# A change to a kernel

A Trainium2 kernel in raw Bass. Each change is traced through the code before it is run; then its result is given, and at the end why.

## The inputs

From the reference program:

~~~python
kernel_name = 'mk_gnn_ffn_d2_gnn_r16_70a71f'
~~~

The reference program's inputs, by name, type and shape:

~~~text
x: float32 [6250, 256]
src: int32 [100000]
dst: int32 [100000]
edge_attr_64: float32 [100000, 64]
L0_gnn_u: float32 [64, 128]
L0_gnn_W1: float32 [448, 512]
L0_gnn_b1: float32 [512]
L0_gnn_W2: float32 [512, 256]
L0_gnn_b2: float32 [256]
L0_ffn_Wr: float32 [256, 8]
L0_ffn_br: float32 [8]
L0_ffn_W1: float32 [8, 256, 512]
L0_ffn_b1: float32 [8, 512]
L0_ffn_W2: float32 [8, 512, 256]
L0_ffn_b2: float32 [8, 256]
L0_ffn_gamma: float32 [256]
L0_ffn_beta: float32 [256]
L1_gnn_W: float32 [256, 256]
L1_ffn_gate_w: float32 [256, 8]
L1_ffn_gate_b: float32 [8]
L1_ffn_w1: float32 [8, 256, 1024]
L1_ffn_b1: float32 [8, 1024]
L1_ffn_w2: float32 [8, 1024, 256]
L1_ffn_b2: float32 [8, 256]
~~~

## The kernel

This version passes the check below. Parts that the changes do not touch are left out, as marked.

~~~python
import concourse.bass as bass
from concourse import mybir
from contextlib import ExitStack
NODES, EDGES, D, DE, DG = 6250, 100000, 256, 64, 128
P = 125
T, ET = NODES // P, EDGES // P
GT = 2
G, N = T // GT, GT * P
EB = 10
B = ET // EB
K = 5
HID0, HID1, HID2 = 512, 512, 1024
E, CAP = 8, 977
SLOTS = 1000
ST = SLOTS // P
DC = DE + 1
HB = B // 2
# ... lines 18 to 24 stand in the diff
PROB, MEAN, RSTD, TOKEN = range(D, D + 4)
XW = D + 4
EPS = 1e-5
FMAX = 3.4028234663852886e38
class Steps:
    def __init__(self, sem=None):
        self.sem, self.base, self.k = sem, 0, 0
    def up(self):
        self.k += 1
        return 1
    def value(self):
        return self.base + self.k
def in_turns(eng, steps, body, total, head, tail, unit, first=0):
    per = 0
    for g in range(first, first + head):
        had = steps.value()
        body(g)
        per = steps.value() - had
    start = steps.value()
    with eng.Fori((first + head) // unit, (total - tail) // unit) as i:
        for s in range(unit):
            g = i * unit + s
            steps.base, steps.k = start + (g - first - head) * per, 0
            body(g, s)
            assert steps.k == per
    steps.base, steps.k = start + (total - tail - first - head) * per, 0
    for g in range(total - tail, total):
        body(g)
def uses(g, s, each):
    return g * (each // 2) + (each - s * (each // 2))
def build(nc, a, out):
# ... lines 56 to 58 left out
    with ctx:
        def sb(name, shape, dt=f32):
            return ctx.enter_context(nc.sbuf_tensor(name, shape, dt))
        def sem(name):
            return ctx.enter_context(nc.semaphore(name))
# ... lines 64 to 67 left out
        def dram(name, rows, cols):
            return nc.dram_tensor(name, (rows, cols), f32, kind="Internal").ap()
        edge_sum = [dram(f"edge_sum{k}", NODES + P, DC) for k in range(K)]
        node_sum = [dram(f"node_sum{k}", NODES + P, D) for k in range(K)]
        hid_x = nc.dram_tensor("hid_x", (G, 128, 4 * N), f32, kind="Internal").ap()
        h_rows = dram("h_rows", NODES, D)
        slot_x = dram("slot_x", E * SLOTS + NODES, XW)
        x_area = area("x", [128, T * D])
        x = x_area[0:P, :].rearrange("p (t d) -> p t d", t=T)
        big = area("big", [128, T * XW])
        mid = area("mid", [128, 10240])
        hT = area("hT", [128, 2, 8, N])
# ... lines 80 to 83 left out
        xTg = area("xTg", [128, 2, 2, N])
        aT = sb("aT", [DE, 2, N])
# ... lines 86 to 92 left out
        before = sb("before", [P, P])
# ... lines 94 to 147 left out
        gb = sb("gb", [P, E])
        b1E = sb("b1E", [128, 2, 8])
        b2E = sb("b2E", [P, 2, D])
        ps = ctx.enter_context(nc.psum_tensor("ps", [128, 8, 512], f32))
        def cut(area, rows, at, size):
            return area[0:rows, at:at + size], at + size
        rowb, o = cut(big, P, 0, 2 * EB * P)
        S, o = cut(big, P, o, 2 * EB * P)
        SL, o = cut(big, P, o, EB * P)
        va, o = cut(big, P, o, 2 * EB * DC)
        ma, o = cut(big, P, o, 2 * EB * DC)
        oh, o = cut(big, P, o, 2 * EB * (P + T))
        SL = SL.rearrange("p (t q) -> p t q", t=EB)
        rowb = rowb.bitcast(i32).rearrange("p (s t q) -> p s t q", s=2, t=EB)
        S = S.rearrange("p (s t q) -> p s t q", s=2, t=EB)
        va = va.rearrange("p (s t d) -> p s t d", s=2, t=EB)
        ma = ma.rearrange("p (s t d) -> p s t d", s=2, t=EB)
        oh = oh.bitcast(bf16)
        ohl = oh[:, 0:4 * EB * P].rearrange("p (s t q) -> p s t q", s=2, t=2 * EB)
        ohh = oh[:, 4 * EB * P:4 * EB * (P + T)].rearrange("p (s t q) -> p s t q", s=2, t=2 * EB)
        hi, lo = mid[0:P, 0:ET], mid[0:P, ET:2 * ET]
        hl_i = mid[0:P, 2 * ET:3 * ET].bitcast(i32)
        hl_w = mid[0:P, 3 * ET:4 * ET]
        raw_i = mid[0:100, 4 * ET:4 * ET + 2000].bitcast(i32).rearrange("t (k c p) -> t k c p", k=2, c=8)
        raw_f = hT[0:100, 1, :, :].rearrange("t c n -> t (c n)").rearrange("t (k c p) -> t k c p", k=2, c=8)
        w_at = mid[0:P, 1600:1600 + MB * EB]
        t_at = mid[0:P, 2450:2450 + MB * EB]
        step_i = mid[0:P, 3300:3300 + MB * EB]
        step_ii = hits_i = mid[0:P, 8400:8400 + MB * EB].bitcast(i32)
        sel = mid[0:100, 4150:4150 + 4 * MB * EB].rearrange("t (k q) -> t k q", k=4)
# ... lines 178 to 184 stand in the diff
        wA1x = mid[:, 7386:7386 + 2 * HID0].rearrange("p (c f) -> p c f", c=2)
        wU = mid[:, 8410:8410 + HID0]
        xnT = big[:, 0:2 * NODES].rearrange("p (c n) -> p c n", c=2)
        wB1 = mid[:, 0:2 * 2 * HID1].rearrange("p (c f) -> p c f", c=2)
        wB2 = mid[:, 2048:2048 + 8 * D].rearrange("p (c d) -> p c d", c=8)
        wrow = wk[0:1, 0].rearrange("a t d -> a (t d)")[:, 0:2 * P].rearrange("a (k p) -> a k p", k=2)
        b2rows = wk[0:1, 1]
        hb = xg
        mg = mid[0:P, 0:2 * EB * D].rearrange("p (s t d) -> p s t d", s=2, t=EB)
        ms = mid[0:P, 2 * EB * D:4 * EB * D].rearrange("p (s t d) -> p s t d", s=2, t=EB)
        acc = big[0:P, T * (XW - D):T * XW].rearrange("p (t d) -> p t d", t=T)
        onto = mid[0:P, 5120:5120 + 2 * EB * P].rearrange("p (s t q) -> p s t q", s=2, t=EB)
        off = mid[0:P, 7620:7620 + EB * P].rearrange("p (t q) -> p t q", t=EB)
        tab = mid[0:P, 0:2 * K * GT * D].rearrange("p (s k t d) -> p s k t d", s=2, k=K, t=GT)
        sent = big[0:P, 0:T * XW].rearrange("p (t d) -> p t d", t=T)
        gate = mid[0:P, 5120:5120 + 12 * T * E].rearrange("p (k q) -> p k q", k=12)
        gate3 = gate.rearrange("p k (t e) -> p k t e", t=T)
        g50 = xg[:, :, :, :].rearrange("p s t d -> p (s t d)")[:, 0:16 * T].rearrange("p (k t) -> p k t", k=16)
        sc_idx = sb("sc_idx", [P, T], u32)
        no_token = away[:, 0, 0:ST]
        out_idx = idx_b[:, :, 0:ST]
        xe = big[0:P, 0:2 * ST * XW].rearrange("p (s t d) -> p s t d", s=2, t=ST)
        w1E = mid[:, 0:2 * 2 * HID2].rearrange("p (s c f) -> p s c f", s=2, c=2)
        w2E = mid[:, 4096:4096 + 2 * 8 * D].rearrange("p (s c d) -> p s c d", s=2, c=8)
        def over(name, area, at, shape):
            return nc.alloc_sbuf_tensor_at(name, shape, f32r, offset=place[area] + 4 * at)
        h_lo = over("h_lo", "x", 0, [128, 2, 8, N])
        xT_lo = over("xT_lo", "x", 4000, [128, 2, 2, N])
        h_whole = x_area[:, 5000:5000 + 8 * N].rearrange("p (m n) -> p m n", m=8)
        w1_hi = [over("w1_hi0", "x", 7000, [128, 2, HID2]), over("w1_hi1", "big", 2 * ST * XW, [128, 2, HID2])]
        w2_hi = [over("w2_hi0", "x", 7000 + 2 * HID2, [128, 8, D]), over("w2_hi1", "big", 2 * ST * XW + 2 * HID2, [128, 8, D])]
        w1_lo = over("w1_lo", "mid", 0, [128, 2, 2, HID2])
        w2_lo = over("w2_lo", "mid", 4096, [128, 2, 8, D])
        h_hi = over("h_hi", "hT", 0, [128, 2, 8, N])
        xT_hi = over("xT_hi", "xTg", 0, [128, 2, 2, N])
        nanw = mid[0:P, 8192:8192 + 4 * GT * D].rearrange("p (k t d) -> p k t d", k=4, t=GT)
        x_in = a["x"].rearrange("(t p) d -> p t d", p=P)
        out_v = out.rearrange("(t p) d -> p t d", p=P)
        attr = a["edge_attr_64"].rearrange("(t p) d -> p t d", p=P)
        h_v = h_rows.rearrange("(t p) d -> p t d", p=P)
        ns_v = [t[0:NODES, :].rearrange("(t p) d -> p t d", p=P) for t in node_sum]
        es_v = [t[0:NODES, :].rearrange("(t p) d -> p t d", p=P) for t in edge_sum]
        sx_v = slot_x[0:E * SLOTS, :].rearrange("(e p t) d -> e p t d", e=E, t=ST)
        s_dve, s_pool, s_act = sem("dve_steps"), sem("pool_steps"), sem("act_steps")
        s_raw, s_x, s_wA, s_cst, s_wB, s_b2r = sem("raw_ends_in"), sem("x_in"), sem("wA_in"), sem("small_in"), sem("wB_in"), sem("b2rows_in")
        s_zero, s_zeroed, s_ztab = sem("zeros_set"), sem("scratch_zeroed"), sem("tables_zeroed")
        s_iota, s_const = sem("iotas_set"), sem("constants_set")
        s_rawf, s_rawT, s_ends = sem("ends_as_float"), sem("ends_transposed"), sem("ends_in_columns")
        s_row, s_va = [sem(f"edge_rows_in{i}") for i in range(2)], [sem(f"edge_attr_in{i}") for i in range(2)]
# ... lines 234 to 240 stand in the diff
        s_bA, s_bAset = sem("u_term_in_psum"), sem("biasA_set")
        s_v0, s_r0, s_x0 = sem("ln0_var"), sem("ln0_rstd"), sem("ln0_rows")
        s_t0, s_t0e, s_h0 = sem("ln0_T_in_psum"), sem("ln0_T_in_sbuf"), sem("x_hidden_in_psum")
        s_o0, s_o0e = sem("mlp_out_in_psum"), sem("mlp_out_read")
        s_v1, s_r1, s_x1, s_t1, s_t1e = sem("ln1_var"), sem("ln1_rstd"), sem("ln1_rows"), sem("ln1_T_in_psum"), sem("ln1_T_in_sbuf")
        s_mean, s_lg, s_e1, s_e1x, s_e2x, s_rid = sem("mean_set"), sem("logits_in_psum"), sem("router_args"), sem("router_exp"), sem("router_rows"), sem("router_ids")
        s_wb, s_wbc, s_wBs = sem("router_w_in_psum"), sem("router_w_set"), sem("wB2_scaled")
        s_hB, s_hBe, s_oB, s_oBe = sem("ffn0_hidden_in_psum"), sem("ffn0_hidden_in_sbuf"), sem("ffn0_out_in_psum"), sem("ffn0_out_read")
        s_vB, s_rB = sem("lnB_var"), sem("lnB_rstd")
        s_v2, s_r2, s_x2, s_t2, s_t2e = sem("ln2_var"), sem("ln2_rstd"), sem("ln2_rows"), sem("ln2_T_in_psum"), sem("ln2_T_in_sbuf")
        s_hm, s_hrow, s_hw = sem("h_in_psum"), sem("h_in_sbuf"), [sem(f"h_written{i}") for i in range(2)]
        s_dsel, s_ga, s_mmm, s_mcp = sem("msg_select_set"), [sem(f"msg_gathered{i}") for i in range(2)], sem("msg_sums_in_psum"), sem("msg_sums_in_sbuf")
        s_flag, s_sch, s_schp, s_sched, s_wrd = sem("flag_set"), sem("schedule_args"), sem("schedule_products"), sem("schedule_set"), sem("dst_counts_read")
        s_onto, s_offs, s_gk, s_pair, s_acc, s_accz = sem("window_select_set"), sem("window_offsets_set"), [sem(f"step_gathered{i}") for i in range(2)], sem("step_sums_in_psum"), sem("step_sums_added"), sem("window_sums_zeroed")
        s_idx = sem("step_indices_set")
        s_dvf, s_fz, s_fzd, s_fs = sem("dve_steps_unsorted"), sem("unsorted_zeros_set"), sem("node_tables_zeroed"), sem("node_tables_summed")
        s_drow = [sem(f"dst_rows_in{i}") for i in range(2)]
        s_mt = [sem(f"msg_scattered{k}") for k in range(K)]
        s_nt = [sem(f"node_tables_in{i}") for i in range(2)]
        s_nadd = sem("node_tables_added")
        s_v3, s_r3, s_x3, s_x3c, s_t3, s_t3e, s_l3, s_l3e = sem("ln3_var"), sem("ln3_rstd"), sem("ln3_rows"), sem("ln3_rows_kept"), sem("ln3_T_in_psum"), sem("ln3_T_in_sbuf"), sem("gate_in_psum"), sem("gate_in_sbuf")
        s_ga1, s_gexp, s_goh, s_grk, s_slots = sem("gate_args"), sem("gate_exp"), sem("gate_onehot"), sem("gate_ranks"), sem("slots_set")
        s_disp = sem("rows_dispatched")
        s_xe, s_wE = [sem(f"slot_rows_in{i}") for i in range(2)], [sem(f"wE_in{i}") for i in range(2)]
        s_t5, s_t5hi, s_t5lo = sem("slots_T_in_psum"), sem("slots_T_hi"), sem("slots_T_lo")
        s_whi, s_wlo, s_h5, s_h5e, s_hhi, s_hlo = sem("wE_hi"), sem("wE_lo"), sem("ffn1_hidden_in_psum"), sem("ffn1_hidden_in_sbuf"), sem("ffn1_hidden_hi"), sem("ffn1_hidden_lo")
        s_o5, s_o5e = sem("ffn1_out_in_psum"), sem("ffn1_out_read")
        s_xn, s_y5, s_base, s_sc = sem("slot_rows_normalised"), sem("results_set"), sem("x3_written"), [sem(f"results_scattered{i}") for i in range(2)]
        QN = E * ST // GT
        QE = ST // GT
        HALF = (2, 3, 6, 7)
        def of_expert(e, es, j):
            return (e, es, j) if j < QE else (e + 1, 1 - es, j - QE)
        def weight_piece(k, w1_, w2_):
            return w1_[:, k, :] if k < 2 else w2_[:, 4 * (k - 2):4 * (k - 1), :]
        block = ctx.enter_context(nc.Block())
        @block.sync
        def _(sp):
            steps = Steps()
            sp.dma_start(raw_i[:, 0], a["src"].rearrange("(c t p) -> t c p", c=8, p=P)).then_inc(s_raw, 16)
            sp.dma_start(raw_i[:, 1], a["dst"].rearrange("(c t p) -> t c p", c=8, p=P)).then_inc(s_raw, 16)
            def load_block(b, s=None):
                s = b % 2 if s is None else s
                if not (isinstance(b, int) and b < 2):
                    sp.wait_ge(s_emm, b - 1)
                sp.dma_start(rowb[:, s], a["src"][bass.ds(b * (EB * P), EB * P)].partition_broadcast(P)
                             .rearrange("p (t q) -> p t q", t=EB)).then_inc(s_row[s], 16)
                sp.dma_start(va[:, s, :, 0:DE], attr[:, bass.ds(b * EB, EB), :]).then_inc(s_va[s], 16)
            in_turns(sp, steps, load_block, AHEAD - 4, 2, 0, 2)
            sp.wait_ge(s_sched, 1)
            w1 = a["L0_gnn_W1"]
            sp.dma_start(wA1x, w1[0:D, :].rearrange("(c p) f -> p c f", p=128)).then_inc(s_wA, 16)
            sp.dma_start(wU, w1[D + DE:D + DE + DG, :]).then_inc(s_wA, 16)
            sp.dma_start(wA1e, w1[D:D + DE, :]).then_inc(s_wA, 16)
# ... lines 295 to 305 stand in the diff
                    sp.wait_ge(s_h1e, g * 2 - 2)
                sp.dma_start(hx[:, s], hid_x[bass.ds(g, 1)].rearrange("a p (m n) -> p (a m) n", m=4)).then_inc(s_hxin[s], 16)
            for k in range(K):
                sp.wait_ge(s_tab[k], 16 * EB // K * B)
# ... lines 310 to 322 stand in the diff
                sp.dma_start(wB1[:, :, k * HID1:(k + 1) * HID1],
                             a["L0_ffn_W1"][bass.ds(e, 1)].rearrange("a (c p) f -> p (a c) f", p=128)).then_inc(s_wB, 16)
                sp.dma_start(wB2[:, 4 * k:4 * k + 4, :],
                             a["L0_ffn_W2"][bass.ds(e, 1)].rearrange("a (c p) d -> p (a c) d", p=128)).then_inc(s_wB, 16)
                with nc.allow_non_contiguous_dma(reason="a bias as a column"):
                    sp.dma_start(bB1[:, 4 * k:4 * k + 4],
                                 a["L0_ffn_b1"][bass.ds(e, 1)].rearrange("a (c p) -> p (a c)", p=128)).then_inc(s_wB, 16)
                sp.dma_start(b2rows[:, k, :], a["L0_ffn_b2"][bass.ds(e, 1)]).then_inc(s_b2r, 16)
            def store_h(g, s=None):
                s = g % 2 if s is None else s
                sp.wait_ge(s_hrow, g + 1)
                sp.dma_start(h_v[:, bass.ds(g * GT, GT), :], hb[:, s]).then_inc(s_hw[s], 16)
            in_turns(sp, steps, store_h, G, 2, 3, 2)
            def load_dst(b, s=None):
                s = b % 2 if s is None else s
                if isinstance(b, int) and b < 2:
                    sp.wait_ge(s_t2, G)
                else:
                    sp.wait_ge(s_dsel, b - 1)
                sp.dma_start(rowb[:, s], a["dst"][bass.ds(b * (EB * P), EB * P)].partition_broadcast(P)
                             .rearrange("p (t q) -> p t q", t=EB)).then_inc(s_drow[s], 16)
            def load_tables(g, s=None):
                s = g % 2 if s is None else s
                if not (isinstance(g, int) and g < 2):
                    sp.wait_ge(s_fs, g - 1)
                for k in range(K):
                    sp.dma_start(tab[:, s, k], ns_v[k][:, bass.ds(g * GT, GT), :]).then_inc(s_nt[s], 16)
            with sp.If_eq(sp.to_reg(sp.value_load(in_order[0:1, 0:1], min_val=0, max_val=1)), 0):
                in_turns(sp, steps, load_dst, B, 2, 2, 2)
                for k in range(K):
                    sp.wait_ge(s_mt[k], 16 * EB // K * B)
# ... lines 354 to 382 left out
        def _(act):
# ... lines 384 to 386 left out
            for k in range(K):
# ... lines 388 to 403 left out
            def edge_copy(b, s=None, tiles=0, slots=False):
                s = b % 2 if s is None else s
                act.wait_ge(s_emm, b + 1)
                if not (isinstance(b, int) and b < 2):
                    for k in range(K):
                        act.wait_ge(s_tab[k], 16 * EB // K * (b - 1))
                act.activation(ma[:, s].rearrange("p (h t) d -> p h (t d)", h=2),
                               ps[0:P, 2 + 2 * s:4 + 2 * s, 0:EB // 2 * DC], ACT.Copy)
# ... lines 412 to 418 left out
            in_turns(act, steps, lambda b, s=None: edge_copy(b, s, tiles=1), T - SZ, 0, 0, 2, first=SZ)
            in_turns(act, steps, edge_copy, AHEAD, 0, 0, 2, first=T - SZ)
# ... lines 421 to 427 left out
            def T0_copy(g, s):
                act.wait_ge(s_t0, g + 1)
                act.activation(xTg[:, s], ps[:, s, 0:2 * N].rearrange("p (c n) -> p c n", c=2), ACT.Copy).then_inc(s_t0e, 1)
            def hidden_x(g, s):
                if not (isinstance(g, int) and g == 0):
                    act.wait_ge(s_hxw, g * 16)
                for m in range(4):
                    act.wait_ge(s_h0, g * 4 + (m + 1))
                    act.activation(hT[:, s, m, :], ps[:, 6 + m % 2, 0:N], ACT.Identity, bias=biasA[:, m:m + 1]).then_inc(s_hx, 1)
# ... lines 437 to 448 left out
            def aT_copy(g, s):
                act.wait_ge(s_aT, g + 1)
                act.activation(aT[:, s], ps[0:DE, 6, s * N:(s + 1) * N], ACT.Copy).then_inc(s_aTe, 1)
# ... lines 452 to 457 left out
            def T1_copy(g, s):
                act.wait_ge(s_t1, g + 1)
                for c in range(2):
                    i_ = act.activation(xnT[:, c, bass.ds(g * N, N)], ps[:, 7, c * N:(c + 1) * N], ACT.Copy,
                                        accum_out=msum[:, c, bass.ds(g, 1)])
                i_.then_inc(s_t1e, 1)
            def mlp(g, s=None):
# ... lines 465 to 475 left out
            in_turns(act, steps, mlp, G, 2, 3, 2)
# ... lines 477 to 488 left out
            def h_copy(g, s, turns):
                act.wait_ge(s_t2, g + 1)
                act.activation(xTg[:, s], ps[:, s, 0:2 * N].rearrange("p (c n) -> p c n", c=2), ACT.Copy).then_inc(s_t2e, 1)
# ... lines 492 to 497 left out
            def ffn0(g, s, turns):
# ... lines 499 to 501 left out
                for m in range(8):
                    act.wait_ge(s_hB, g * 8 + (m + 1))
                    act.activation(hT[:, s, m, :], ps[:, 2 + m % 2, 0:N], ACT.Gelu, bias=bB1[:, m:m + 1]).then_inc(s_hBe, 1)
# ... lines 505 to 526 left out
            def msg_copy(b, s=None):
                s = b % 2 if s is None else s
                act.wait_ge(s_mmm, b + 1)
                if not (isinstance(b, int) and b < 2):
                    for k in range(K):
                        act.wait_ge(s_mt[k], 16 * EB // K * (b - 1))
# ... lines 533 to 536 left out
            with act.Else():
                act.wait_ge(s_fz, 1)
                for k in range(K):
# ... lines 540 to 542 left out
                act.wait_ge(s_fzd, 16 * 8 * K)
            def gate_copy(g, s=None):
# ... lines 545 to 551 left out
                act.activation(xTg[:, s], ps[:, s, 0:2 * N].rearrange("p (c n) -> p c n", c=2), ACT.Copy).then_inc(s_t3e, 1)
# ... lines 553 to 557 left out
            def T5_hi(q, s):
                act.wait_ge(s_t5, q + 1)
                act.activation(xT_hi[:, s], ps[:, s, 0:2 * N].rearrange("p (c n) -> p c n", c=2), ACT.Copy).then_inc(s_t5hi, 1)
            def hidden5(q, s, es):
# ... lines 562 to 567 left out
                for i in range(4):
# ... lines 569 to 571 left out
                    for m in (2 * i, 2 * i + 1):
                        i_ = act.activation(h_whole[:, m, :], ps[:, HALF[i], m % 2 * N:(m % 2 + 1) * N], ACT.Relu, bias=b1E[:, es, m:m + 1])
# ... lines 574 to 599 left out
        def _(pool):
# ... lines 601 to 621 left out
            nc.gpsimd.tensor_scalar(spare[:, :], iota_i[:, 0:1], float(NODES), None, ALU.add).then_inc(s_pool, steps.up())
            pool.wait_ge(s_pool, steps.value())
            nc.gpsimd.iota(step_ii, [[1, MB * EB]], base=0, channel_multiplier=0).then_inc(s_pool, steps.up())
            nc.gpsimd.iota(iota_i[:, 0:8], [[100, 8]], base=0, channel_multiplier=1).then_inc(s_pool, steps.up())
            for k in range(EB - 1):
                nc.gpsimd.memset(pow2[:, k:k + 1], float(1 << k)).then_inc(s_pool, steps.up())
            for k in range(2):
                nc.gpsimd.memset(va[:, k, :, DE:DC], 1.0).then_inc(s_pool, steps.up())
            pool.wait_ge(s_pool, steps.value())
            nc.gpsimd.tensor_copy(tile_no[:, :], iota_i[:, 0:8]).then_inc(s_pool, steps.up())
            pool.wait_ge(s_pool, steps.value())
            nc.gpsimd.memset(iota_i[:, :], 0).then_inc(s_const, 1)
            pool.wait_ge(s_ztab, 16 * 3 * K)
            def edge_scatter(b, s=None):
                s = b % 2 if s is None else s
                pool.wait_ge(s_ecp, b + 1)
                for i in range(EB):
                    k = i % K
                    if not (isinstance(b, int) and b == 0 and i < K):
                        pool.wait_ge(s_tab[k], b * (16 * EB // K) + 16 * (i // K))
                    pool.nop(nofuse=True)
                    nc.gpsimd.indirect_dma_start(edge_sum[k], bass.IndirectOffsetOnAxis(idx_a[:, s, i:i + 1], 0),
                                                 ma[:, s, i, :], None, compute_op=ALU.add).then_inc(s_tab[k], 16)
            def root(ready, done, n, out_, in_):
                pool.wait_ge(ready, n)
                nc.gpsimd.tensor_tensor(out_, in_, neg_half[:, 0:in_.shape[1]], ALU.pow).then_inc(done, 1)
            in_turns(pool, steps, edge_scatter, AHEAD, 2, 0, 2)
            root(s_v0, s_r0, 1, rstd1[:, :], rstd1[:, :])
            pool.wait_ge(s_deg, 1)
            nc.gpsimd.tensor_tensor(dis[:, :], deg[:, :], neg_half[:, :], ALU.pow).then_inc(s_pool, steps.up())
            pool.wait_ge(s_pool, steps.value())
# ... lines 653 to 671 stand in the diff
                root(s_v2, s_r2, g + 1, rstd2[:, s, :], var2[:, s, :])
            in_turns(pool, steps, ffn0_roots, G, 2, 3, 2)
            pool.wait_ge(s_hw[0], 16 * ((G + 1) // 2))
            pool.wait_ge(s_hw[1], 16 * (G // 2))
            def step_gather(b, s=None):
                s = b % 2 if s is None else s
                pool.wait_ge(s_idx, b + 1)
                if not (isinstance(b, int) and b < 2):
                    pool.wait_ge(s_pair, (b - 1) * (EB // 2))
                pool.nop(nofuse=True)
                for i in range(EB):
                    nc.gpsimd.indirect_dma_start(mg[:, s, i, :], None, h_rows, bass.IndirectOffsetOnAxis(idx_a[:, s, i:i + 1], 0)).then_inc(s_gk[s], 16)
            def gather(b, s):
                pool.wait_ge(s_dsel, b + 1)
                if not (isinstance(b, int) and b < 2):
                    pool.wait_ge(s_mmm, b - 1)
                pool.nop(nofuse=True)
                for i in range(EB):
                    nc.gpsimd.indirect_dma_start(mg[:, s, i, :], None, h_rows, bass.IndirectOffsetOnAxis(idx_a[:, s, i:i + 1], 0)).then_inc(s_ga[s], 16)
            def messages(b, s=None):
                s = b % 2 if s is None else s
                if not (isinstance(b, int) and b == B - 1):
                    gather(b + 1, 1 - s)
                pool.wait_ge(s_mcp, b + 1)
                for i in range(EB):
                    k = i % K
                    if not (isinstance(b, int) and b == 0 and i < K):
                        pool.wait_ge(s_mt[k], b * (16 * EB // K) + 16 * (i // K))
                    pool.nop(nofuse=True)
                    nc.gpsimd.indirect_dma_start(node_sum[k], bass.IndirectOffsetOnAxis(idx_b[:, s, i:i + 1], 0),
# ... lines 702 to 704 left out
            with pool.Else():
                pool.wait_ge(s_fzd, 16 * 8 * K)
# ... lines 707 to 716 left out
            def hidden_lo(q, s):
                if not (isinstance(q, int) and q < 2):
                    pool.wait_ge(s_o5, q - 1)
                for i in range(4):
                    m = slice(2 * i, 2 * i + 2)
                    pool.wait_ge(s_hhi, q * 4 + (i + 1))
                    nc.gpsimd.tensor_tensor(h_lo[:, s, m, :], h_whole[:, m, :], h_hi[:, s, m, :].bitcast(f32), ALU.subtract).then_inc(s_hlo, 1)
            def scatter_results(q, es, j):
                pool.wait_ge(s_y5, q + 1)
                pool.nop(nofuse=True)
                for t in range(GT):
                    nc.gpsimd.indirect_dma_start(out, bass.IndirectOffsetOnAxis(out_idx[:, es, GT * j + t:GT * j + t + 1], 0), yb[:, j % 2, t, :],
                                                 None, bounds_check=NODES - 1, oob_is_err=False).then_inc(s_sc[j % 2], 16)
# ... lines 730 to 743 left out
        def _(dve):
# ... lines 745 to 749 left out
            def settle_fixed():
                settle()
                dve.nop(nofuse=True)
# ... lines 753 to 772 left out
            def rows_to_add(s, col, rows, done, c=st):
# ... lines 774 to 780 left out
                v.tensor_tensor(rows, dup[:, s], col, ALU.add).then_inc(done, 1)
# ... lines 782 to 849 left out
            at = w_at[0:1, :].rearrange("a (b k) -> a b k", k=EB)
            ws = hits[1][0:1, 0:MB * (EB - 1)].rearrange("a (b k) -> a b k", k=EB - 1)
            v.tensor_tensor(ws, at[:, :, 1:EB], at[:, :, 0:EB - 1], ALU.subtract).then_inc(s_dve, st.up())
# ... lines 853 to 857 left out
            v.scalar_tensor_tensor(words[:, :], wsum[:, :], 64.0, at[:, :, 0:1].rearrange("a b k -> a (b k)"), ALU.mult, ALU.add).then_inc(s_dve, st.up())
# ... lines 859 to 871 left out
            def edges_and_stats(b, s=None):
                edge_select(b, s)
                tiles = (b - (HB + PLAN)) * 5
                dve.nop(nofuse=True)
# ... lines 876 to 879 left out
                    v.bn_aggr(mv5[:, t, :], stat5[:, t, :]).then_inc(s_dve, st.up())
                settle()
                v.tensor_copy(mv1[:, bass.ds(tiles, 5), :], mv5[:, :, :]).then_inc(s_dve, st.up())
                settle()
            dve.wait_ge(s_x, 16 * (T - SZ))
            in_turns(dve, st, edges_and_stats, AHEAD, 2, 0, 2, first=HB + PLAN)
            v.tensor_scalar(rstd1[:, :], mv1[:, :, 1:2].rearrange("p t a -> p (t a)"), EPS, None, ALU.add).then_inc(s_v0, 1)
            def ahead(g, s=None):
                s = g % 2 if s is None else s
                edge_select(g + AHEAD, s)
                if not (isinstance(g, int) and g < 2):
                    dve.wait_ge(s_t0, g - 1)
                for t in range(GT):
                    n = bass.ds(g * GT + t, 1)
                    i_ = v.tensor_scalar(xg[:, s, t, :], x[:, n, :].rearrange("p a d -> p (a d)"),
                                         mv1[:, n, 0:1].rearrange("p a d -> p (a d)"), rstd1[:, n], ALU.subtract, ALU.mult)
                i_.then_inc(s_x0, 1)
            dve.wait_ge(s_r0, 1)
            in_turns(dve, st, ahead, G, 2, 1, 2)
            edge_select(B - 1)
            def ln_stats(rows, s, stat_, mv_of, var_, ready):
                dve.nop(nofuse=True)
                for t in range(GT):
                    v.bn_stats(stat_[:, s, t, :], rows(t)).then_inc(s_dve, st.up())
                settle_fixed()
                for t in range(GT):
                    v.bn_aggr(mv_of(t), stat_[:, s, t, :]).then_inc(s_dve, st.up())
                settle()
                for t in range(GT):
# ... lines 909 to 916 stand in the diff
                v.tensor_scalar(inv[:, s, :], rows[:, :, DE:DC].rearrange("p t a -> p (t a)"), 1.0, None, ALU.max).then_inc(s_dve, st.up())
                settle()
                v.reciprocal(inv[:, s, :], inv[:, s, :]).then_inc(s_dve, st.up())
                settle()
                v.tensor_tensor(ag[:, s], rows[:, :, 0:DE], inv[:, s, :].unsqueeze(2).to_broadcast([P, GT, DE]), ALU.mult).then_inc(s_a0, 1)
            def add_hidden(g, s):
                dve.wait_ge(s_hxin[s], uses(g, s, 16))
                for j in range(2):
                    half = hx[:, s, 2 * j:2 * j + 2, :]
                    dve.wait_ge(s_h1, g * 2 + (j + 1))
                    v.tensor_tensor(half, half, ps[:, 2 + j, 0:2 * N].rearrange("p (m n) -> p m n", m=2), ALU.add).then_inc(s_hadd, 1)
            def ln1_rows(g, s):
                dve.wait_ge(s_r1, g + 1)
                if not (isinstance(g, int) and g < 2):
                    dve.wait_ge(s_t1, g - 1)
                for t in range(GT):
                    n = bass.ds(g * GT + t, 1)
                    i_ = v.tensor_scalar(xh[:, s, t, :], x[:, n, :].rearrange("p a d -> p (a d)"),
                                         mv2[:, s, t, 0:1], rstd1[:, n], ALU.subtract, ALU.mult)
                i_.then_inc(s_x1, 1)
            def mlp(g, s=None):
                fixed = isinstance(g, int)
                s = g % 2 if s is None else s
                if not (fixed and g == G - 1):
                    add_hidden(g + 1, 1 - s)
                if not (fixed and g == 0):
                    ln1_rows(g - 1, 1 - s)
                if not (fixed and g >= G - 2):
                    edge_means(g + 2, s)
                xs = x[:, bass.ds(g * GT, GT), :]
                dve.wait_ge(s_o0, g + 1)
                v.tensor_tensor(yb[:, s], ps[0:P, 4 + s, :].rearrange("p (t d) -> p t d", t=GT),
                                b2A[:, :].unsqueeze(1).to_broadcast([P, GT, D]), ALU.add).then_inc(s_o0e, 1)
                dve.wait_ge(s_o0e, g + 1)
                v.tensor_tensor(xs, xs, yb[:, s], ALU.add).then_inc(s_dve, st.up())
                settle()
                ln_stats(lambda t: x[:, bass.ds(g * GT + t, 1), :].rearrange("p a d -> p (a d)"), s, stat2,
                         lambda t: mv2[:, s, t, :], var2, s_v1)
                v.tensor_copy(mv1[:, bass.ds(g * GT, GT), :], mv2[:, s]).then_inc(s_dve, st.up())
            dve.wait_ge(s_cst, 160)
# ... lines 957 to 963 stand in the diff
            settle()
            v.tensor_scalar(mean[:, :], mean[:, :], 1.0 / NODES, None, ALU.mult).then_inc(s_mean, 1)
            dve.wait_ge(s_lg, 1)
            v.tensor_tensor(rt[:, 1, :], ps[0:1, 6, 0:E], rt[:, 0, :], ALU.add).then_inc(s_dve, st.up())
            settle()
            def less_max(dst, src_, n):
                v.tensor_reduce(rt[:, 9, 6:7], src_, AX, ALU.max).then_inc(s_dve, st.up())
                settle()
                v.tensor_scalar(dst, src_, rt[:, 9, 6:7], None, ALU.subtract).then_inc(s_e1, 1)
                dve.wait_ge(s_e1x, n)
            def over_sum(dst, src_, at):
                v.reciprocal(rt[:, 9, at + 1:at + 2], rt[:, 9, at:at + 1]).then_inc(s_dve, st.up())
                settle()
                v.tensor_scalar(dst, src_, rt[:, 9, at + 1:at + 2], None, ALU.mult).then_inc(s_dve, st.up())
                settle()
            less_max(rt[:, 1, :], rt[:, 1, :], 1)
            over_sum(rt[:, 3, :], rt[:, 2, :], 0)
            v.tensor_scalar(rt[:, 6, :], rt[:, 3, :], float(NODES), None, ALU.mult).then_inc(s_dve, st.up())
            settle()
            v.reciprocal(rt[:, 7, :], rt[:, 6, :]).then_inc(s_dve, st.up())
            settle()
            v.tensor_scalar(rt[:, 8, :], rt[:, 7, :], float(CAP), 1.0, ALU.mult, ALU.min).then_inc(s_dve, st.up())
            settle()
            v.tensor_tensor(rt[:, 4, :], rt[:, 3, :], rt[:, 8, :], ALU.mult).then_inc(s_dve, st.up())
            settle()
            less_max(rt[:, 4, :], rt[:, 4, :], 2)
            over_sum(rt[:, 12, :], rt[:, 5, :], 2)
            v.max(rt[:, 13, :], rt[:, 12, :]).then_inc(s_dve, st.up())
            settle()
            v.max_index(rt_id[:, :], rt[:, 13, :], rt[:, 12, :]).then_inc(s_rid, 1)
# ... lines 994 to 1041 left out
            def step_add(b, s=None):
                word = dve.value_load(words[0:1, bass.ds(b, 1)], min_val=0, max_val=(64 << (EB - 1)) - 1)
                w, goes_on = dve.snap(word & 63), dve.snap(word >> 6)
                for k in range(EB):
                    row = acc[:, bass.ds(nc.s_assert_within(w, 0, T - 1, skip_runtime_bounds_check_because="the walk ends at the last window"), 1), :].rearrange("p a d -> p (a d)")
# ... lines 1047 to 1053 left out
            def msg_select(b, s, turn):
                c = unsorted
                dve.wait_ge(s_drow[s], turn * 16)
                if not (isinstance(b, int) and b < 2):
                    dve.wait_ge(s_mmm, b - 1)
                    for k in range(K):
                        dve.wait_ge(s_mt[k], (b - 1) * (16 * EB // K))
# ... lines 1061 to 1065 left out
            def sum_tables(g, s, turn):
                c = unsorted
                dve.wait_ge(s_nt[s], turn * (16 * K))
                for k in range(1, K):
                    o_ = acc[:, bass.ds(g * GT, GT), :] if k == K - 1 else yb[:, s]
                    v.tensor_tensor(o_, tab[:, s, 0] if k == 1 else yb[:, s], tab[:, s, k], ALU.add).then_inc(
                        s_fs if k == K - 1 else c.sem, 1 if k == K - 1 else c.up())
                    if k < K - 1:
# ... lines 1074 to 1174 left out
            def T5_lo(q, s):
                dve.wait_ge(s_t5hi, q + 1)
                v.tensor_tensor(xT_lo[:, s], ps[:, s, 0:2 * N].rearrange("p (c n) -> p c n", c=2), xT_hi[:, s].bitcast(f32), ALU.subtract).then_inc(s_t5lo, 1)
# ... lines 1178 to 1184 left out
            def expert_out(e, es=None):
                fixed = isinstance(e, int)
                es = e % 2 if es is None else es
                for j in range(QE):
# ... lines 1189 to 1191 left out
                    if j == 0:
                        token = xe[:, es, :, TOKEN:TOKEN + 1].rearrange("p t a -> p (t a)")
                        v.tensor_scalar(no_token, token, 0.0, float(NODES + 1), ALU.is_equal, ALU.mult).then_inc(s_dve, st.up())
# ... lines 1195 to 1238 left out
        def _(pe):
# ... lines 1240 to 1247 left out
            def edge_sums(b, s=None, first=False, counts=False, last=False):
# ... lines 1249 to 1251 left out
                if not first:
                    pe.wait_ge(s_ecp, b - 1)
                for i in range(2 * EB if counts else 0):
                    mm(ps[0:P, 7, 0:T], ohl[:, s, i, :], ohh[:, s, i, :], start=(first and s == 0 and i == 0), stop=(last and s == 1 and i == 2 * EB - 1))
                for i in range(EB):
                    i_ = mm(ps[0:P, 2 + 2 * s + i // 5, (i % 5) * DC:(i % 5 + 1) * DC], S[:, s, i, :], va[:, s, i, :], start=True, stop=True)
                i_.then_inc(s_emm, 1)
            edge_sums(0, first=True, counts=True)
            edge_sums(1, first=True, counts=True)
            in_turns(pe, steps, lambda b, s=None: edge_sums(b, s, counts=True), HB - 2, 0, 0, 2, first=2)
# ... lines 1262 to 1270 left out
            for h in range(2):
                q = slice(h * MB * EB // 2, (h + 1) * MB * EB // 2)
# ... lines 1273 to 1275 left out
            for c in range(8):
# ... lines 1277 to 1279 left out
                for k in range(2):
                    for h in range(2):
                        q = slice(h * MB * EB // 2, (h + 1) * MB * EB // 2)
# ... lines 1283 to 1287 left out
            in_turns(pe, steps, edge_sums, AHEAD, 0, 0, 2, first=HB + PLAN)
# ... lines 1289 to 1294 left out
            def T0(g, s):
# ... lines 1296 to 1298 left out
                for t in range(GT):
                    for c in range(2):
                        i_ = tr(ps[:, s, c * N + t * P:c * N + (t + 1) * P], xg[:, s, t, c * 128:(c + 1) * 128], ident[0:P, 0:P])
                i_.then_inc(s_t0, 1)
            def hidden_x(g, s):
                pe.wait_ge(s_t0e, g + 1)
                for m in range(4):
# ... lines 1306 to 1309 left out
                    for c in range(2):
                        i_ = mm(ps[:, 6 + m % 2, 0:N], wA1x[:, c, m * 128:(m + 1) * 128], xTg[:, s, c, :], start=(c == 0), stop=(c == 1))
# ... lines 1312 to 1321 left out
            def means_T(g, s):
# ... lines 1323 to 1327 left out
                pe.nop(nofuse=True)
                for t in range(GT):
                    i_ = tr(ps[0:DE, 6, s * N + t * P:s * N + (t + 1) * P], ag[:, s, t, :], ident[0:P, 0:P])
                i_.then_inc(s_aT, 1)
            def hidden(g, s):
                pe.wait_ge(s_aTe, g + 1)
                for j in range(2):
                    if not (isinstance(g, int) and g == 0):
                        pe.wait_ge(s_hadd, g * 2 + (j - 1))
                    for m in (2 * j, 2 * j + 1):
                        i_ = mm(ps[:, 2 + j, m % 2 * N:(m % 2 + 1) * N], wA1e[:, m * 128:(m + 1) * 128], aT[:, s, :], start=True, stop=True)
                    i_.then_inc(s_h1, 1)
            def T1(g, s):
# ... lines 1341 to 1343 left out
                for t in range(GT):
                    for c in range(2):
                        i_ = tr(ps[:, 7, c * N + t * P:c * N + (t + 1) * P], xh[:, s, t, c * 128:(c + 1) * 128], ident[0:P, 0:P])
                i_.then_inc(s_t1, 1)
            def mlp(g, s=None):
# ... lines 1349 to 1367 left out
            in_turns(pe, steps, mlp, G, 2, 3, 2)
# ... lines 1369 to 1380 left out
            def T2(g, s):
# ... lines 1382 to 1384 left out
                for t in range(GT):
                    for c in range(2):
                        i_ = tr(ps[:, s, c * N + t * P:c * N + (t + 1) * P], xh[:, s, t, c * 128:(c + 1) * 128], ident[0:P, 0:P])
# ... lines 1388 to 1396 left out
            def ffn0(g, s=None):
                fixed = isinstance(g, int)
                s = g % 2 if s is None else s
                for m in range(8):
                    if not (fixed and g == 0 and m < 2):
                        pe.wait_ge(s_hBe, g * 8 + (m - 1))
                    for c in range(2):
                        i_ = mm(ps[:, 2 + m % 2, 0:N], wB1[:, c, m * 128:(m + 1) * 128], xnT[:, c, bass.ds(g * N, N)], start=(c == 0), stop=(c == 1))
# ... lines 1405 to 1432 left out
            def msg_sums(b, s, turns, first=False):
                pe.wait_ge(s_dsel, b + 1)
                pe.wait_ge(s_ga[s], turns * (16 * EB))
                if not first:
# ... lines 1437 to 1449 left out
            with pe.Else():
                msg_sums(0, 0, 1, first=True)
# ... lines 1452 to 1456 left out
            def T3(g, s):
# ... lines 1458 to 1460 left out
                for t in range(GT):
                    for c in range(2):
                        i_ = tr(ps[:, s, c * N + t * P:c * N + (t + 1) * P], xh[:, s, t, c * 128:(c + 1) * 128], ident[0:P, 0:P])
# ... lines 1464 to 1480 left out
            def T5(q, s):
# ... lines 1482 to 1484 left out
                for t in range(GT):
                    for c in range(2):
                        i_ = tr(ps[:, s, c * N + t * P:c * N + (t + 1) * P], xh[:, s, t, c * 128:(c + 1) * 128], ident[0:P, 0:P])
                i_.then_inc(s_t5, 1)
            def hidden5(q, s, es):
                pe.wait_ge(s_t5lo, q + 1)
                for i in range(4):
                    if not (isinstance(q, int) and q == 0):
                        pe.wait_ge(s_h5e, q * 4 + (i - 3))
                    for m in (2 * i, 2 * i + 1):
                        f = slice(m * 128, (m + 1) * 128)
                        for c in range(2):
                            o_ = ps[:, HALF[i], m % 2 * N:(m % 2 + 1) * N]
# ... lines 1498 to 1501 left out
            def out5(q, s, es):
# ... lines 1503 to 1506 left out
                for t in range(GT):
                    rows, o_ = slice(t * P, (t + 1) * P), ps[0:P, 4 + s, t * D:(t + 1) * D]
                    for m in range(8):
                        mm(o_, h_hi[:, s, m, rows], w2_hi[es][:, m, :], start=(m == 0), stop=False)
                        mm(o_, h_hi[:, s, m, rows], w2_lo[:, es, m, :], start=False, stop=False)
                        i_ = mm(o_, h_lo[:, s, m, rows], w2_hi[es][:, m, :], start=False, stop=(m == 7))
# ... lines 1513 to 1535 left out
def kernel(**inputs):
# ... lines 1537 to 1546 left out
    out = nc.dram_tensor("out_0", (NODES, D), mb.dt.float32, kind="ExternalOutput").ap()
    build(nc, aps, out)
    return run(nc, [arrays], core_ids=[0]).results[0]["out_0"]
~~~

## The check

Each version is built for the chip and then run in the instruction-level simulator with its race detector on. The run must end, and the outputs must be finite and agree with the reference within bounds. A version can fail by a data race, a semaphore race, a deadlock, NaN or inf, wrong values, a read of memory that it has not written, or a refusal by the build. The simulator fills memory that was never written with NaN and refuses most reads of bytes that still belong to an earlier tile.

## Change 1, to the kernel above

~~~diff
--- before.py
+++ after.py
@@ -18,7 +18,7 @@
 PLAN = 4
 STAT = T // 5
 AHEAD = HB + PLAN + STAT
-CT = 10
+CHUNKS = (0, 1, 5, 10, 15, 20, G)
 SZ = 16
 TURNS = ET + T - 1
 MB = -(-TURNS // EB)
@@ -178,7 +178,9 @@
         past = mid[0:T - 1, 7550:7550 + MB * EB]
         hits = [mid[0:P, 8400 + k * MB * EB:8400 + (k + 1) * MB * EB] for k in range(2)]
         agg = mid[0:P, 0:T * DC].rearrange("p (t d) -> p t d", t=T)
-        part = mid[0:P, 3250:3250 + (K - 1) * CT * DC].rearrange("p (k t d) -> p k t d", k=K - 1, t=CT)
+        CN = GT * max(b - a for a, b in zip(CHUNKS, CHUNKS[1:]))
+        part = [area_[0:P, at:at + (K - 1) * CN * DC].rearrange("p (k t d) -> p k t d", k=K - 1, t=CN)
+                for area_, at in ((mid, T * DC), (big, CHUNKS[3] * N), (big, NODES + CHUNKS[3] * N))]
         wA1e = mid[0:DE, 5850:5850 + HID0]
         wA2 = mid[:, 6362:6362 + 4 * D].rearrange("p (c d) -> p c d", c=4)
         hx = mid[:, 7386:7386 + 2 * 4 * N].rearrange("p (s m n) -> p s m n", s=2, m=4)
@@ -234,7 +236,7 @@
         s_esel, s_emm, s_ecp = sem("edge_select_set"), sem("edge_sums_in_psum"), sem("edge_sums_in_sbuf")
         s_tab = [sem(f"edge_scattered{k}") for k in range(K)]
         s_deg, s_dis = sem("degrees_set"), sem("dis_set")
-        s_part, s_added = sem("edge_tables_in"), sem("edge_tables_added")
+        s_part, s_added, s_means = [sem(f"edge_tables_in{i}") for i in range(3)], sem("edge_tables_added"), sem("groups_added")
         s_hx, s_hxw, s_hxin = sem("x_hidden_in_sbuf"), sem("x_hidden_written"), [sem(f"x_hidden_back{i}") for i in range(2)]
         s_a0, s_aT, s_aTe = sem("edge_means_set"), sem("edge_means_T_in_psum"), sem("edge_means_T_in_sbuf")
         s_h1, s_hadd, s_h1e = sem("edge_hidden_in_psum"), sem("hidden_added"), sem("hidden_in_sbuf")
@@ -295,11 +297,11 @@
             sp.dma_start(wA2, a["L0_gnn_W2"].rearrange("(c p) d -> p c d", p=128)).then_inc(s_wA, 16)
             in_turns(sp, steps, load_block, B, 0, 0, 2, first=AHEAD - 4)
             def load_chunk(c):
-                if c:
-                    sp.wait_ge(s_added, c * (K - 1))
+                n = slice(CHUNKS[c] * GT, CHUNKS[c + 1] * GT)
+                if c >= 3:
+                    sp.wait_ge(s_added, (c - 2) * (K - 1))
                 for k in range(K):
-                    sp.dma_start(part[:, k - 1] if k else agg[:, c * CT:(c + 1) * CT, :],
-                                 es_v[k][:, c * CT:(c + 1) * CT, :]).then_inc(s_part, 16)
+                    sp.dma_start(part[c % 3][:, k - 1, 0:n.stop - n.start] if k else agg[:, n, :], es_v[k][:, n, :]).then_inc(s_part[c % 3], 16)
             def load_hidden(g, s=None):
                 s = g % 2 if s is None else s
                 if not (isinstance(g, int) and g < 2):
@@ -310,13 +312,15 @@
             load_chunk(0)
             sp.wait_ge(s_hxw, 16 * G)
             load_hidden(0)
+            load_chunk(1)
             load_hidden(1)
-            load_chunk(1)
-            for c in range(2, T // CT):
+            load_hidden(2)
+            load_chunk(2)
+            for c in range(3, len(CHUNKS) - 1):
+                for g in range(CHUNKS[c - 1] - 2, CHUNKS[c] - 2):
+                    load_hidden(g)
                 load_chunk(c)
-                load_hidden(c)
-            load_hidden(T // CT)
-            in_turns(sp, steps, load_hidden, G, 0, 3, 2, first=T // CT + 1)
+            in_turns(sp, steps, load_hidden, G, 0, 3, 2, first=CHUNKS[-2] - 2)
             sp.wait_ge(s_rid, 1)
             for k in range(2):
                 e = sp.value_load(rt_id[0:1, k:k + 1], min_val=0, max_val=E - 1)
@@ -653,19 +657,25 @@
             nc.gpsimd.tensor_tensor(dis[:, :], dis[:, :], has[:, :], ALU.mult).then_inc(s_dis, 1)
             in_turns(pool, steps, edge_scatter, B, 0, 0, 2, first=AHEAD)
             def sum_chunk(c):
-                rows = agg[:, c * CT:(c + 1) * CT, :]
-                pool.wait_ge(s_part, 16 * K * (c + 1))
+                first, n = CHUNKS[c] * GT, (CHUNKS[c + 1] - CHUNKS[c]) * GT
+                rows = agg[:, first:first + n, :]
+                pool.wait_ge(s_part[c % 3], 16 * K * (c // 3 + 1))
                 for k in range(K - 1):
-                    nc.gpsimd.tensor_tensor(rows, rows, part[:, k], ALU.add).then_inc(s_added, 1)
+                    nc.gpsimd.tensor_tensor(rows, rows, part[c % 3][:, k, 0:n], ALU.add).then_inc(s_added, 1)
                     pool.wait_ge(s_added, c * (K - 1) + k + 1)
+                pool.nop().then_inc(s_means, n // GT)
             def mlp_roots(g, s=None):
                 s = g % 2 if s is None else s
                 root(s_v1, s_r1, g + 1, rstd1[:, bass.ds(g * GT, GT)], var2[:, s, :])
             sum_chunk(0)
-            for c in range(1, T // CT):
+            sum_chunk(1)
+            mlp_roots(0)
+            sum_chunk(2)
+            for c in range(3, len(CHUNKS) - 1):
+                for g in range(CHUNKS[c - 1] - 4, CHUNKS[c] - 4):
+                    mlp_roots(g)
                 sum_chunk(c)
-                mlp_roots(c - 1)
-            in_turns(pool, steps, mlp_roots, G, 0, 3, 2, first=T // CT - 1)
+            in_turns(pool, steps, mlp_roots, G, 0, 3, 2, first=CHUNKS[-2] - 4)
             def ffn0_roots(g, s=None):
                 s = g % 2 if s is None else s
                 root(s_vB, s_rB, g + 1, rstd[:, s, :], var[:, s, :])
@@ -909,8 +919,7 @@
                     i_ = v.tensor_scalar(var_[:, s, t:t + 1], mv_of(t)[:, 1:2], EPS, None, ALU.add)
                 i_.then_inc(ready, 1)
             def edge_means(g, s):
-                chunk = g * GT // CT if isinstance(g, int) else T // CT - 1
-                dve.wait_ge(s_added, (K - 1) * (chunk + 1))
+                dve.wait_ge(s_means, g + 1)
                 if not (isinstance(g, int) and g < 2):
                     dve.wait_ge(s_aT, g - 1)
                 rows = agg[:, bass.ds(g * GT, GT), :]
@@ -957,7 +966,7 @@
             edge_means(0, 0)
             edge_means(1, 1)
             add_hidden(0, 0)
-            in_turns(dve, st, mlp, G, 4, 3, 2)
+            in_turns(dve, st, mlp, G, 2, 3, 2)
             ln1_rows(G - 1, (G - 1) % 2)
             dve.wait_ge(s_t1e, G)
             v.tensor_reduce(mean[:, :], msum[:, :, :], AX, ALU.add).then_inc(s_dve, st.up())
~~~

### Trace

1. Hunks in order.
 - `CT` becomes `CHUNKS = (0, 1, 5, 10, 15, 20, G)`, six chunks counted in groups.
 - `part` becomes three buffers, one in `mid` and two in `big`.
 - `s_part` becomes three semaphores, and `s_means` is new.
 - SP's `load_chunk` rotates over the three buffers and runs ahead two chunks.
 - SP's order of `load_hidden` and `load_chunk` changes.
 - Pool's `sum_chunk` adds a nop that increments `s_means`, and the order of `mlp_roots` against the sums changes.
 - DVE's `edge_means` waits on `s_means`.
 - DVE's `mlp` loop head goes from 4 to 2.

2. Sizes. T=50, G=25, N=250, DC=65, K=5. The longest chunk is 5 groups, so CN=10, and each buffer holds 4*10*65 = 2600 words. `part[0]` is `mid` 3250..5850, which ends where `wA1e` begins and starts where `agg` ends (50*65=3250). `part[1]` is `big` from 10*250=2500 to 5100. `part[2]` is `big` 8750 to 11350. `big` has 50*260=13000 words, so all three fit.

3. What else lives in `big` at the first loads? `S` is 2500..5000, `SL` 5000..6250, `va` 6250..7550, `ma` 7550..8850, then `oh`. Before `load_chunk(0)` SP waits `s_tab[k]` at 16*2*80 = 2560 for every k, so every edge scatter has landed. These scatters follow `s_ecp` and so the matmuls that read `S` and `va`. Loads of chunks 1 and 2 therefore follow those uses; this overlap closes.

4. Counts. Chunks 0..5 go to buffers 0,1,2,0,1,2. Pool waits `16 * K * (c // 3 + 1)`: 80 for c=0,1,2 and 160 for c=3,4,5. The second load into a buffer is issued after `s_added >= (c - 2) * 4`: 4 for c=3, the end of sum 0; 8 for c=4, the end of sum 1; 12 for c=5. No two chunks in flight share one semaphore, and reuse of a buffer against its previous sum is ordered.

5. `s_means`. The increments are 1, 4, 5, 5, 5, 5, giving 1, 5, 10, 15, 20, 25. `edge_means(g)` waits g+1: g=0 needs 1, g=5 needs 6 (chunk 2), g=15 needs 16 (chunk 4), g=24 needs 25. Could the nop fire early, being a sequencer instruction? Each add is followed by `pool.wait_ge(s_added, c * (K - 1) + k + 1)`, so the last add has completed before the nop. The value is sound.

6. Loops. DVE `mlp` with head 2 and tail 3: g=0,1, then i from 1 to 10 for g=2..21, then 22,23,24. Symbolic g is now served by the `g + 1` wait. SP's tail loop starts at 20-2=18: i=9,10 give 18..21, then 22..24. The explicit ones are 0,1,2, then 3..7, 8..12, 13..17. Pool's roots are 0, then 1..5, 6..10, 11..15, then 16..24. None is missed or repeated.

7. Deadlock? Chunk 3 is loaded after `load_hidden(7)`, which waits `s_h1e >= 12`, group 5's hidden. That needs `edge_means(5)` in DVE `mlp(3)`, hence chunk 2, summed after root 0. Root 0 needs `mlp(0)`, whose `edge_means(2)` needs only chunk 1. For chunk 4, `load_hidden(12)` waits 22, group 10, which needs chunk 3, summed after root 5. For chunk 5, `load_hidden(17)` waits 32, group 15, which needs chunk 4, summed after root 10. Sum 5 follows root 15, from `mlp(15)`, which needs `edge_means(17)`, inside chunk 4. No cycle shows in the printed lines.

8. The other user of `big` in this phase. `xnT = big[:, 0:2 * NODES]`, split by c, and ACT's `T1_copy(g)` writes `xnT[:, c, bass.ds(g * N, N)]` for both c. For g=10 that is words 2500..2750 and 8750..9000, the first words of `part[1]` and `part[2]`. For g=0..9 it ends at 2500 and at 8750, so those are disjoint. Does T1_copy(10) come after the last use of both buffers?

9. Chunk 4 in `part[1]`. Pool issues roots 6..10, then `sum_chunk(4)`. Root 10 brings `s_r1` to 11. DVE `mlp(11)` runs `ln1_rows(10)`, which waits `dve.wait_ge(s_r1, g + 1)`, 11, then sets `s_x1`; T1(10) and T1_copy(10) follow, and the copy waits only `s_t1`. Could `edge_means` hold this back? `mlp(10)` runs `edge_means(12)`, needing `s_means` 13, met by chunk 3's 15. Inside `mlp(11)`, `ln1_rows(10)` even precedes `edge_means(13)`. The first wait on chunk 4 is `edge_means(15)` in `mlp(13)`. So DVE can pass `ln1_rows(10)`, (11) and (12) without sum 4.

10. Thus ACT's write at `big` 2500..2750 has no ordering with chunk 4's DMA writes into 2500..3150 (k=1 table) or with Pool's reads of `part[1][:, 0, 0:n]`. SP issues that load after `s_h1e >= 22`, near the same time. The DMA's completion on `s_part[1]` is awaited only by Pool, which passes nothing to DVE, PE or ACT before T1_copy(10). The bodies of PE's T1 waits and ACT's `mlp` are left out, but they are untouched and cannot name `s_means`; old `aT` waits for groups up to about 13 reach only chunk 3.

11. Chunk 5 in `part[2]` is worse. SP issues it after `load_hidden(17)`, which waits `s_h1e >= 32`. `add_hidden(15)`, in DVE `mlp(14)`, comes after `ln1_rows(12)`, whose `s_t1` wait of 11 shows T1(10) complete. By then xnT of the early overlapping groups is normally already written. The load puts edge sums over 8750..11350, the c=1 half of groups 10 to 20. `ffn0` later reads `xnT[:, c, bass.ds(g * N, N)]` for every group, so wrong values would follow if the run went on. T1_copy(15) onwards also runs beside sum 5, since root 15 is issued before it.

12. Remaining places. Pool's tensor_tensor on `big` is SBUF only, so legal. `hx` at `mid` 7386..9386 does not meet `part[0]`. `load_hidden` still waits on `s_h1e` for its slot.

13. Weighing. The counts, reuse waits and progress all close. What fails is the lifetime of the two `big` buffers: chunks 4 and 5 remain in use when groups 10 and later of `xnT` are written. The unordered pair of chunk 4's load or sum with T1_copy(10) is met first, and the race detector should report it; spoiled `xnT` ranks second. The forecast is a data race.

Verdict before the run: it fails with a data race (chance of passing: 5 in 100).

### Result

The version failed with a data race.

~~~text
RaceCondition: Single-core race (core 0)
WRITE(big) without proper synchronization with prior op READ(big) which is Pool instruction #866, but this WRITE is only synchronized with Pool instructions through #865.
Prior Instruction I-3154 :  PL TensorTensor wait:S[edge_tables_in1]>=160 out=[dt.float32@mid_set+1950:[[10240, 125], [1, 650]]] in=[dt.float32@mid_set+1950:[[10240, 125], [1, 650]], dt.float32@big_set+2500:[[13000, 125], [1, 650]]] op=AluOpType.add  update:S[edge_tables_added]++1
Current Instruction I-1095 : ACT Activation out=[dt.float32@big_set:R[Activation_tmp_1089][[13000, 128], [1, 250]], dt.float32@msum_set:R[Activation_tmp_1093][[50, 128], [1, 1]]] in=[dt.float32@ps_set+3584:[[4096, 128], [1, 250]], 0, 1, 0] func=ActivationFunctionType.Copy 
~~~

## Trying a fix

Step 10 found this fault: Pool's `TensorTensor`, which waits `edge_tables_in1` >= 160, is chunk 4's first add, reading `big` from 2500. The ACT `Activation` into `big` and `msum` is `T1_copy`, with no order against that read. Step 11's chunk 5 needs the same cure.

~~~diff
--- before.py
+++ after.py
@@ -181,5 +181,5 @@
         CN = GT * max(b - a for a, b in zip(CHUNKS, CHUNKS[1:]))
         part = [area_[0:P, at:at + (K - 1) * CN * DC].rearrange("p (k t d) -> p k t d", k=K - 1, t=CN)
-                for area_, at in ((mid, T * DC), (big, CHUNKS[3] * N), (big, NODES + CHUNKS[3] * N))]
+                for area_, at in ((big, CHUNKS[3] * N), (big, NODES + CHUNKS[4] * N), (mid, T * DC))]
         wA1e = mid[0:DE, 5850:5850 + HID0]
         wA2 = mid[:, 6362:6362 + 4 * D].rearrange("p (c d) -> p c d", c=4)
~~~

Chunk 3 now uses `big` 2500..5100; `edge_means(10)` waits for its sum before `ln1_rows(10)`. Chunk 4 uses 10000..12600, first written by `T1_copy(15)`, after `edge_means(15)`. Chunk 5 moves to `mid`, away from `xnT`. Both fit in 13000 words, and counts stay unchanged. First loads still follow the edge scatters. The remaining risk is a left-out user of these words, or a fault in the last groups that the race hid. Chance of passing: 88 in 100.

The patched version passed the check.

The pass bears out the new buffer places; the patched version was not run on a chip. The patch cures the fault: each `big` buffer's last sum now precedes the first `T1_copy` over it, and chunk 5 leaves `big`. It adds no wait and keeps the three buffers, the chunk sizes and the order of loads and roots, so it gives up nothing of the change. The new order of the three places and the shift of the upper `big` buffer from 8750 to 10000 were not run apart.

## Why change 1 failed

The wait chain to a write must cover another engine's last read of the bytes it overwrites. Here the chain to `T1_copy(10)` takes from Pool only root 10, which is issued just before `sum_chunk(4)`. Before the change the only `part` lay in `mid`, which `xnT` does not touch, so nothing had to order the sums before `T1_copy`. A chip could be harmed: the Trainium skill's page "Trainium Architecture — The Big Picture" says engines run in parallel, joined only by semaphores. Chunk 5's load would also overwrite finished `xnT` words.

The trace in hindsight. The forecast was right. Steps 8 to 10 decided it and name the buffer, chunk and engines of the message.

Step 9 is false in "DVE can pass `ln1_rows(10)`, (11) and (12) without sum 4". Root 11 is issued after `sum_chunk(4)`, so `ln1_rows(11)`, which waits for `s_r1` 12, cannot pass; only `ln1_rows(10)` can. The race needs no more than that. Step 11 slips the same way in "T1_copy(15) onwards": root 16 follows sum 5, so `T1_copy(16)` is ordered after it.

The result settles the doubt about the left-out PE and ACT waits in step 10: none orders this pair.

Step 11's second fault, chunk 5 over `part[2]`, was not reported and was not run alone. The patched version lacks it: chunk 5 lies in `mid`, outside `xnT`.

To carry over. When scratch is placed inside a buffer that a later stage fills progressively, find the first group whose write overlaps it, and check that the semaphore chain to that write starts after the scratch's last read.
